# A change to a kernel

A Trainium2 kernel in Tile. Each change is traced through the code before it is run; then its result is given, and at the end why.

## The kernel

This version passes the check below. Parts that the changes do not touch are left out, as marked.

~~~python
from contextlib import ExitStack
import concourse.bass as bass
import concourse.tile as tile
from concourse import mybir
from concourse._compat import with_exitstack
from concourse.bass import ts
from concourse.masks import make_identity
F32 = mybir.dt.float32
AF = mybir.ActivationFunctionType
ALU = mybir.AluOpType
AX = mybir.AxisListType
PSUM = bass.MemoryType.PSUM
P = 128
B = 8
L = 512
E = 256
KC = E // P
TC = L // P
NS = 16
CG = P // NS
UNITS = E // CG
QR = 4
KCONV = 4
R = 64
FF = 4 * E
FC = FF // P
H = 16
DH = E // H
HP = 32
HG = P // HP
G = H // HG
EPS = 1e-5
_VECS = [
# ... lines 34 to 47 left out
_ROWS = ["ln1_g", "ln1_b", "ffn_b2"]
# ... lines 49 to 51 left out
def layernorm_stats(cx, x, name):
    nc = cx.nc
    st = cx.small.tile([P, TC, 6], F32, tag="st", name=f"st_{name}")
    mv = cx.small.tile([P, TC, 2], F32, tag="mv", name=f"mv_{name}")
    for c in range(TC):
        nc.vector.bn_stats(st[:, c, :], x[:, c, :])
    for c in range(TC):
        nc.vector.bn_aggr(mv[:, c, :], st[:, c, :])
    return mv, inv_sqrt(cx, mv[:, :, 1], 1.0, name)
def inv_sqrt(cx, v, scale, name):
    nc = cx.nc
    ve = cx.small.tile([P, TC], F32, tag="ve", name=f"ve_{name}")
    r = cx.small.tile([P, TC], F32, tag="rs", name=f"rs_{name}")
    nc.vector.tensor_scalar(ve, v, scale, EPS, ALU.mult, ALU.add)
    nc.gpsimd.tensor_tensor(r, ve, cx.neg_half[:, :TC], ALU.pow)
    return r
def normalize(cx, out, x, mv, r):
    for c in range(TC):
        cx.nc.vector.tensor_scalar(
            out[c], x[:, c, :], mv[:, c, 0:1], r[:, c : c + 1], ALU.subtract, ALU.mult
        )
def shift(cx, mv, r, name):
    nb = cx.small.tile([P, TC], F32, tag="nb", name=f"nb_{name}")
    cx.nc.vector.scalar_tensor_tensor(nb, mv[:, :, 0], -1.0, r, ALU.mult, ALU.mult)
    return nb
def normalize_act(cx, out, x, r, nb):
    for c in range(TC):
        cx.nc.scalar.activation(
            out[:, c, :], x[:, c, :], AF.Identity, bias=nb[:, c : c + 1], scale=r[:, c : c + 1]
        )
def to_channels(cx, src, k, tag, name, bufs=None):
    ps = cx.psum.tile([P, L], F32, tag=tag, name=name, bufs=bufs)
    for c in range(TC):
        cx.nc.tensor.transpose(ps[:, ts(c, P)], src[:, c, ts(k, P)], cx.ident)
    return ps
def load_a(cx, w):
# ... lines 88 to 90 left out
    a.in_proj = pool.tile([P, KC, 2 * E], F32, name="w_in")
    nc.sync.dma_start(a.in_proj, w["in_proj"].rearrange("(k p) m -> p k m", p=P))
    nc.sync.dma_start(cx.X[1], w["x"][1].rearrange("(c p) d -> p c d", p=P))
    a.x_proj = pool.tile([P, KC, R + 2 * NS], F32, name="w_x")
    nc.sync.dma_start(a.x_proj, w["x_proj"].rearrange("(k p) m -> p k m", p=P))
    a.dt_proj = pool.tile([R, E], F32, name="w_dt")
    nc.sync.dma_start(a.dt_proj, w["dt_proj"])
    a.out_proj = pool.tile([P, KC, E], F32, name="w_op")
    nc.sync.dma_start(a.out_proj, w["out_proj"].rearrange("(k p) m -> p k m", p=P))
    a.w1 = pool.tile([P, KC, FF], F32, name="w_1")
    nc.sync.dma_start(a.w1, w["w1"].rearrange("(k p) m -> p k m", p=P))
    a.w2 = pool.tile([P, FC, E], F32, name="w_2")
    nc.sync.dma_start(a.w2, w["w2"].rearrange("(k p) m -> p k m", p=P))
    for b in (2, 3, 4):
        nc.sync.dma_start(cx.X[b], w["x"][b].rearrange("(c p) d -> p c d", p=P))
    nc.gpsimd.dma_start(cx.gw, w["gates"].rearrange("g (k p) m -> p g k m", p=P))
    nc.vector.tensor_scalar_mul(cx.gw[:, 4:], cx.gw[:, 4:], 0.5)
    a.A = pool.tile([P, UNITS], F32, name="neg_a")
    nc.scalar.activation(a.A, cx.v["A_log"], AF.Exp)
    nc.vector.tensor_scalar_mul(a.A, a.A, -1.0)
    a.sum = pool.tile([P, QR, HP], F32, name="sum")
# ... lines 112 to 120 left out
def mamba_in(cx, a, t, b):
    nc, v = cx.nc, cx.v
    n = f"a{b}"
    def stats():
        t.x = cx.X[b]
        st = cx.small.tile([P, TC, 6], F32, tag="st", name=f"st_{n}")
        t.mv = cx.small.tile([P, TC, 2], F32, tag="mv_in", bufs=2, name=f"mv_{n}")
        for c in range(TC):
            nc.vector.bn_stats(st[:, c, :], t.x[:, c, :])
        for c in range(TC):
            nc.vector.bn_aggr(t.mv[:, c, :], st[:, c, :])
        ve = cx.small.tile([P, 2, TC], F32, tag="ve2", bufs=2, name=f"ve_{n}")
        t.r = cx.small.tile([P, 2, TC], F32, tag="rs2", bufs=2, name=f"rs_{n}")
        nc.vector.tensor_scalar(ve[:, 0, :], t.mv[:, :, 1], 1.0, EPS, ALU.mult, ALU.add)
        nc.vector.tensor_scalar(
            ve[:, 1, :], t.mv[:, :, 1], 1.0 + EPS, EPS * EPS, ALU.mult, ALU.add
        )
        nc.gpsimd.tensor_tensor(
            t.r.rearrange("p i c -> p (i c)"),
            ve.rearrange("p i c -> p (i c)"),
            cx.neg_half,
            ALU.pow,
        )
    def center():
        t.nb = cx.small.tile([P, TC], F32, tag="nb_u", bufs=2, name=f"nb_u_{n}")
        nc.vector.scalar_tensor_tensor(
            t.nb, t.mv[:, :, 0], -1.0, t.r[:, 0, :], ALU.mult, ALU.mult
        )
        nb = shift(cx, t.mv, t.r[:, 1, :], n)
        t.h = cx.tok.tile([P, TC, E], F32, tag="h", name=f"h_{n}")
        normalize_act(cx, t.h, t.x, t.r[:, 1, :], nb)
    def affine():
        nc.vector.tensor_mul(t.h, t.h, cx.rows3["ln1_g"])
        nc.vector.tensor_add(t.h, t.h, cx.rows3["ln1_b"])
    def square():
        t.ms = cx.small.tile([P, TC], F32, tag="ms", name=f"ms_{n}")
        sq = cx.ch.tile([P, E], F32, tag="sq", bufs=1, name=f"sq_{n}")
        for c in range(TC):
            nc.scalar.activation(sq, t.h[:, c, :], AF.Square, accum_out=t.ms[:, c : c + 1])
    def rms():
        t.rms = inv_sqrt(cx, t.ms, 1.0 / E, f"{n}_r")
    def residual():
        t.u = cx.tok.tile([P, TC, E], F32, tag="u", bufs=3, name=f"u_{n}")
        normalize_act(cx, t.u, t.x, t.r[:, 0, :], t.nb)
        nc.vector.tensor_add(t.u, t.u, t.h)
    def scale():
        for c in range(TC):
            nc.scalar.activation(
                t.h[:, c, :], t.h[:, c, :], AF.Copy, scale=t.rms[:, c : c + 1]
            )
        t.hT = cx.ch.tile([P, KC, L], F32, tag="T", bufs=3, name=f"hT_{n}")
        t.xi = cx.ch.tile([P, KC, KCONV - 1 + L], F32, tag="xi", bufs=1, name=f"xi_{n}")
        t.xc = cx.ch.tile([P, KC, L], F32, tag="xc", name=f"xc_{n}")
        t.zs = cx.ch.tile([P, KC, L], F32, tag="zs", name=f"zs_{n}")
        nc.gpsimd.memset(t.xi[:, :, 0 : KCONV - 1], 0.0)
    def turn(k):
        ps = to_channels(cx, t.h, k, "mm", f"ps_hT_{n}_{k}")
        nc.scalar.activation(t.hT[:, k, :], ps, AF.Copy, scale=v["rms_w"][:, k : k + 1])
    def proj(m):
        ps = cx.psum.tile([P, L], F32, tag="mm", name=f"ps_in_{n}_{m}")
# ... lines 181 to 195 left out
    def conv(k):
        for j in range(KCONV - 1):
            nc.vector.scalar_tensor_tensor(
                t.xc[:, k, :],
                t.xi[:, k, j : j + L],
                v["conv_w"][:, k * KCONV + j : k * KCONV + j + 1],
                t.xc[:, k, :],
                ALU.mult,
                ALU.add,
            )
    def silu_z():
        for k, ps in enumerate(t.z):
            nc.scalar.activation(t.zs[:, k, :], ps, AF.Silu)
    def silu_x():
        nc.scalar.activation(t.xc, t.xc, AF.Silu)
    def xproj():
        ps = cx.psum.tile([P, L], F32, tag="mm", name=f"ps_x_{n}")
# ... lines 213 to 220 left out
        t.dbc = cx.ch.tile([R + 2 * NS, L], F32, tag="dbc", bufs=1, name=f"dbc_{n}")
        nc.scalar.copy(t.dbc, ps[: R + 2 * NS, :])
        t.bc_d = cx.dram.tile([2 * NS, L], F32, tag="bc", name=f"bc_{n}")
        nc.sync.dma_start(t.bc_d, t.dbc[R : R + 2 * NS, :])
        t.dl = cx.ch.tile([P, KC, L], F32, tag="dl", bufs=1, name=f"dl_{n}")
        t.e = cx.tok.tile([P, KC, L], F32, tag="h", name=f"e_{n}")
    def dt(m):
        ps = cx.psum.tile([P, L], F32, tag="mm", name=f"ps_dt_{n}_{m}")
        nc.tensor.matmul(ps, a.dt_proj[:, ts(m, P)], t.dbc[:R, :], start=True, stop=True)
        bias = v["dt_b"][:, m : m + 1]
        nc.scalar.activation(t.dl[:, m, :], ps, AF.Relu, bias=bias)
        nc.scalar.activation(t.e[:, m, :], ps, AF.Abs, bias=bias)
    def rows():
        t.B = cx.bcast.tile([P, L], F32, tag="B", name=f"B_{n}")
        t.C = cx.bcast.tile([P, L], F32, tag="C", name=f"C_{n}")
        for i, to in enumerate((t.B, t.C)):
            nc.sync.dma_start(
                to, t.bc_d[i * NS : (i + 1) * NS, :].unsqueeze(0).to_broadcast([CG, NS, L])
            )
    def soft_exp():
        t.w = cx.tok.tile([P, KC, L], F32, tag="h", name=f"w_{n}")
        nc.scalar.activation(t.e, t.e, AF.Exp, scale=-1.0)
        nc.scalar.activation(t.w, t.e, AF.Identity, bias=cx.one)
    def soft_ln():
        t.ln = cx.ch.tile([P, KC, L], F32, tag="ln", bufs=1, name=f"ln_{n}")
        nc.scalar.activation(t.ln, t.w, AF.Ln)
    def soft():
        nc.vector.scalar_tensor_tensor(t.w, t.w, -1.0, t.e, ALU.add, ALU.subtract)
        nc.vector.tensor_add(t.dl, t.dl, t.ln)
        nc.vector.tensor_sub(t.dl, t.dl, t.w)
    def inputs():
        dx = cx.ch.tile([P, KC, L], F32, tag="dx", bufs=1, name=f"dx_{n}")
        nc.vector.tensor_mul(dx, t.dl, t.xc)
        for what, tile_ in (("dl", t.dl), ("dx", dx)):
            d = cx.dram.tile([KC, P, L], F32, tag=what, name=f"{what}_dram_{n}")
            nc.sync.dma_start(d.rearrange("k p l -> p k l"), tile_)
            setattr(t, what + "_d", d)
    pieces = {
        f.__name__: f
        for f in (
            stats, center, affine, square, rms, residual, scale, silu_z, silu_x, xproj, rows,
            soft_exp, soft_ln, soft, inputs,
        )
    }
    for name, f, count in (("turn", turn, KC), ("proj", proj, 2 * KC), ("conv", conv, KC), ("dt", dt, KC)):
# ... lines 266 to 268 left out
def unit_channels(u):
    return u // 16, u % 4, u // 4 % 4
def load_unit(cx, t, b, u, what):
    k, j, r = unit_channels(u)
    pair = getattr(t, what + "_rep")
    if u % 2 == 0:
        pair[u // 2] = cx.rep.tile(
            [P, 2, L], F32, tag=what, bufs=3 if what == "dl" else 2, name=f"{what}_rep_a{b}_{u}"
        )
    c0 = j * HP + r * CG
    src = getattr(t, what + "_d")[k, c0 : c0 + CG, :]
    cx.nc.sync.dma_start(
        pair[u // 2][:, u % 2, :], src.unsqueeze(1).to_broadcast([CG, NS, L])
    )
def decay(cx, a, t, b, u):
    t.da[u] = cx.psum.tile([P, L], F32, tag="da", bufs=3, name=f"da_a{b}_{u}")
    cx.nc.scalar.activation(
        t.da[u], t.dl_rep[u // 2][:, u % 2, :], AF.Exp, scale=a.A[:, u : u + 1]
    )
def increments(cx, t, b, pair):
    t.bx[pair] = cx.scan.tile([P, 2, L], F32, tag="bx", bufs=2, name=f"bx_a{b}_{pair}")
    cx.nc.gpsimd.tensor_mul(
        t.bx[pair], t.dx_rep[pair], t.B.unsqueeze(1).to_broadcast([P, 2, L])
    )
def scan_unit(cx, t, b, u):
    hs = cx.psum.tile([P, L], F32, tag="hs", bufs=1, name=f"hs_a{b}_{u}")
    cx.nc.vector.tensor_tensor_scan(hs, t.da[u], t.bx[u // 2][:, u % 2, :], 0.0, ALU.mult, ALU.add)
    t.hc[u] = cx.scan.tile([P, L], F32, tag="hc", bufs=5, name=f"hc_a{b}_{u}")
    cx.nc.vector.tensor_mul(t.hc[u], hs, t.C)
def sum_states(cx, a, t, b, quad):
    k, r = quad // QR, quad % QR
    if r == 0:
        t.y[k] = cx.psum.tile([P, L], F32, tag=f"y{k}", bufs=1, name=f"y_a{b}_{k}")
    for j in range(4):
        cx.nc.tensor.matmul(
            t.y[k][head(j), :],
            a.sum[:, r, :],
            t.hc[4 * quad + j],
            start=(r == 0),
            stop=(r == QR - 1),
        )
def mamba_out(cx, a, t, b):
    nc, v = cx.nc, cx.v
    n = f"o{b}"
    def gate_out(k):
        nc.vector.scalar_tensor_tensor(
            t.xc[:, k, :], t.xc[:, k, :], v["D"][:, k : k + 1], t.y[k], ALU.mult, ALU.add
        )
        nc.vector.tensor_mul(t.zs[:, k, :], t.zs[:, k, :], t.xc[:, k, :])
    def proj(i):
        c0 = 2 * i
        ps = cx.psum.tile([P, 2, E], F32, tag="mm", name=f"ps_op_{n}_{c0}")
# ... lines 321 to 329 left out
        nc.vector.tensor_add(t.u[:, c0 : c0 + 2, :], t.u[:, c0 : c0 + 2, :], ps)
    def bias():
        nc.gpsimd.tensor_add(t.x, t.x, cx.rows3["ffn_b2"])
    def residual():
        nc.gpsimd.tensor_add(t.x, t.x, t.u)
    def stats():
        t.mv2, t.r2 = layernorm_stats(cx, t.u, n)
    def norm():
        t.un = cx.tok.tile([P, TC, E], F32, tag="h", name=f"un_{n}")
        normalize_act(cx, t.un, t.u, t.r2, shift(cx, t.mv2, t.r2, n))
        t.h2 = cx.ch.tile([P, KC, L], F32, tag="T", bufs=3, name=f"h2_{n}")
    def turn(k):
        ps = to_channels(cx, t.un, k, "mm", f"ps_h2_{n}_{k}")
        nc.scalar.activation(
            t.h2[:, k, :],
            ps,
            AF.Identity,
            bias=v["b2"][:, k : k + 1],
            scale=v["g2"][:, k : k + 1],
        )
    def up(i):
        half, m0 = i // 4, i % 4 * 2
        if m0 == 0:
            t.f = cx.ch.tile([P, FC, L // 2], F32, tag="f", bufs=1, name=f"f_{n}_{half}")
        ps = cx.psum.tile([P, 2, L // 2], F32, tag="mm", name=f"ps_f_{n}_{i}")
# ... lines 355 to 370 left out
    def down(c):
        ps = cx.psum.tile([P, E], F32, tag="mm", name=f"ps_f2_{n}_{c}")
        for m in range(FC):
            nc.tensor.matmul(
                ps,
                t.f[:, m, ts(c % 2, P)],
                a.w2[:, m, :],
                start=(m == 0),
                stop=(m == FC - 1),
            )
        nc.vector.tensor_add(t.x[:, c, :], t.x[:, c, :], ps)
    pieces = {f.__name__: f for f in (bias, residual, stats, norm)}
    for name, f, count in (
        ("gate", gate_out, KC), ("proj", proj, 2), ("turn", turn, KC), ("up", up, 8), ("down", down, TC),
# ... lines 385 to 388 left out
GATES = (("f", 0.5), ("i", 0.5), ("g", 1.0))
WO = 3
def first_state(cx, name):
    s = cx.state.tile([P, KC, L], F32, tag="c", name=f"c_{name}_in")
    for k in range(KC):
        cx.nc.vector.tensor_copy(
            s[:, k, :], cx.twice_c[:, k : k + 1].to_broadcast([P, L])
        )
    return s
def gate(cx, n, g, m, xT, s, act, tag):
    nc = cx.nc
    ps = cx.psum.tile([P, L], F32, tag=tag, name=f"ps_{GATES[g][0]}{m}_{n}")
    for at, rhs in ((g, xT), (4 + g, s)):
# ... lines 402 to 410 left out
        act, ps, AF.Tanh, bias=cx.gate_b[:, g * KC + m : g * KC + m + 1], scale=GATES[g][1]
    )
def recurrent_step(cx, d, b, tok, tok_tag, ch, ch_tag):
# ... lines 414 to 416 left out
    def stats():
        t.x = cx.X[b]
        t.mv, t.r = layernorm_stats(cx, t.x, n)
    def norm():
        t.xn = tok.tile([P, TC, E], F32, tag=tok_tag, name=f"xn_{n}")
        normalize_act(cx, t.xn, t.x, t.r, shift(cx, t.mv, t.r, n))
    def turn(k):
        if k == 0:
            t.xT = ch.tile([P, KC, L], F32, tag=ch_tag[0], bufs=ch_tag[1], name=f"xT_{n}")
        ps = to_channels(cx, t.xn, k, cx.fill, f"ps_xT_{n}_{k}")
        nc.scalar.copy(t.xT[:, k, :], ps)
        if k == KC - 1 and d.keep:
            d.xT[b] = cx.xdram.tile([P, KC, L], F32, tag=f"xT{b}", name=f"xT_dram_{n}")
            nc.sync.dma_start(d.xT[b], t.xT)
    def product(g, m):
        if g == 0:
            t.act = [
                cx.tmp.tile([P, L], F32, tag=f"act_{what}", name=f"act_{what}{m}_{n}")
                for what, _ in GATES
            ]
        gate(cx, n, g, m, t.xT, d.s, t.act[g], cx.fill)
    def update(m):
        if m == 0:
            t.s = cx.state.tile([P, KC, L], F32, tag="c", name=f"c_{n}")
        f, i, g = t.act
        for what, by in ((f, d.s[:, m, :]), (i, g)):
            nc.vector.scalar_tensor_tensor(what, what, 1.0, by, ALU.add, ALU.mult)
        nc.vector.scalar_tensor_tensor(t.s[:, m, :], f, 0.5, i, ALU.mult, ALU.add)
        if m == KC - 1:
            d.s = t.s
    def output(i):
        if i == 0:
            t.pre = tok.tile([P, TC, E], F32, tag="pre", bufs=1, name=f"pre_{n}")
        ps = cx.psum.tile([P, 2, E], F32, tag=cx.fill, name=f"ps_o_{n}_{i}")
        for j in range(2):
            for k in range(KC):
                nc.tensor.matmul(
                    ps[:, j, :],
                    t.xT[:, k, ts(2 * i + j, P)],
                    cx.gw[:, WO, k, :],
                    start=(k == 0),
                    stop=(k == KC - 1),
                )
        nc.scalar.copy(t.pre[:, 2 * i : 2 * i + 2, :], ps)
        if i == 1:
            d.pre[b] = cx.xdram.tile([P, TC, E], F32, tag=f"pre{b}", name=f"pre_dram_{n}")
            nc.sync.dma_start(d.pre[b], t.pre)
    pieces = {f.__name__: f for f in (stats, norm)}
    for name, f, count in (("turn", turn, KC), ("update", update, KC), ("output", output, 2)):
# ... lines 466 to 471 left out
def state_output(cx, name, s, tag):
    nc = cx.nc
    cu = cx.out.tile([P, TC, E], F32, name=f"cu_{name}")
    for i in range(2):
        ps_c = cx.psum.tile([P, 2, E], F32, tag=tag, name=f"ps_cu_{name}_{i}")
# ... lines 477 to 491 left out
def step_output(cx, n, x, xT, cu):
    nc = cx.nc
    for c0 in range(0, TC, 2):
        ps_o = cx.psum.tile([P, 2, E], F32, tag="gate", name=f"ps_o_{n}_{c0}")
# ... lines 496 to 504 left out
        th = cx.out.tile([P, 2, E], F32, tag="th", bufs=2, name=f"th_{n}_{c0}")
# ... lines 506 to 508 left out
SLOTS = """
| o.gate1 q.g0 i.residual
| o.proj0 o.proj1 i.scale q.update0
| q.f1 i.turn0 i.turn1 o.stats o.bias
# ... lines 513 to 516 left out
| i.xproj o.down0
| i.dt0 i.dt1 o.down1 i.rows i.soft_exp
| c.gate0 o.up4 o.up5 o.up6 i.soft_ln
| o.up7 i.soft o.down2
| i.inputs q.g1 o.down3
| q.update1 q.output0 r.stats
| r.norm q.output1 e.stats
| r.turn0 r.turn1 e.center e.affine r.f0
| r.i0 e.square e.rms
""".strip().split("\n")
KEPT = (0, 4)
def mamba_and_recurrence(cx, a, w, d):
    nc = cx.nc
    T = [Ctx() for _ in range(B)]
    parts = {}
    for b, t in enumerate(T):
        t.da, t.hc, t.bx, t.dl_rep, t.dx_rep, t.y = {}, {}, {}, {}, {}, {}
# ... lines 534 to 536 left out
        for who, ahead, pieces in (
            ("e", 2, i), ("i", 1, i), ("c", 0, o), ("o", -1, o), ("r", -1, r), ("q", -2, r),
        ):
            parts[who, b - ahead] = pieces
    def run(b, names):
        for one in names.split():
            who, what = one.split(".")
            if (who, b) in parts:
                parts[who, b][what]()
    first = parts["i", -1]
    for what in (
        "stats center affine square rms residual scale turn0 turn1 proj0 proj1 conv0 conv1 "
        "proj2 proj3 silu_z silu_x xproj dt0 dt1 rows soft_exp soft_ln soft inputs"
    ).split():
        first[what]()
    for what, count in (("dl", 6), ("dx", 4)):
        for u in range(count):
            load_unit(cx, T[0], 0, u, what)
    run(-1, "e.stats e.center e.affine e.square e.rms")
# ... lines 556 to 558 left out
    for b in range(B + 2):
        t = T[b] if b < B else None
        after = T[b + 1] if b + 1 < B else None
        for slot, text in enumerate(SLOTS):
            early, late = text.split("|")
            if slot % 2 == 0 and (slot > 0 or b > 0):
                quad = slot // 2 - 1
                if quad >= 0:
                    if t:
                        sum_states(cx, a, t, b, quad)
                elif b <= B:
                    sum_states(cx, a, T[b - 1], b - 1, 7)
            if t:
# ... lines 572 to 576 left out
                for u in (2 * slot, 2 * slot + 1):
                    scan_unit(cx, t, b, u)
            run(b, early)
            late = late.split()
            for i in range(2):
# ... lines 582 to 586 left out
                half = len(late) // 2
                run(b, " ".join(late[half:] if i else late[:half]))
            if t:
                for what, ahead in (("dl", 6), ("dx", 4)):
                    for u in (2 * slot + ahead, 2 * slot + ahead + 1):
# ... lines 592 to 595 left out
            if slot == 14 and 2 <= b <= 4:
                old = b - 1
                cx.spilled[old] = cx.xdram.tile([P, TC, E], F32, tag=f"x{old}", name=f"x_dram_{old}")
                nc.sync.dma_start(cx.spilled[old], cx.X[old])
                cx.X[b + 3] = cx.X[old]
                nc.sync.dma_start(
                    cx.X[b + 3], w["x"][b + 3].rearrange("(c p) d -> p c d", p=P)
                )
def head(j):
    return slice(j * HP, (j + 1) * HP)
def load_attention(cx, w, pool):
    nc = cx.nc
    rows = pool.tile([P, len(_ROWS2), E], F32, name="rows2")
    nc.gpsimd.dma_start(rows, w["rows2"].partition_broadcast(P))
    for i, name in enumerate(_ROWS2):
        cx.rows[name] = rows[:, i, :]
        cx.rows3[name] = rows[:, i : i + 1, :].to_broadcast([P, TC, E])
    cx.uo = pool.tile([P, KC, E], F32, name="uo")
    nc.gpsimd.dma_start(cx.uo, w["uo"].rearrange("(k p) m -> p k m", p=P))
    nc.gpsimd.tensor_scalar_mul(cx.uo, cx.uo, 0.5)
    cx.watt = pool.tile([P, G, P], F32, name="watt")
    nc.gpsimd.dma_start(cx.watt, w["watt"].rearrange("g p m -> p g m"))
    cx.wv = pool.tile([P, G, E], F32, name="wv")
    nc.gpsimd.dma_start(cx.wv, w["wv"].rearrange("g p m -> p g m"))
    cx.ow = pool.tile([P, KC, E], F32, name="ow")
    nc.gpsimd.dma_start(cx.ow, w["ow"].rearrange("(k p) m -> p k m", p=P))
def fixed_tiles(cx):
# ... lines 623 to 625 left out
    for what in ("xp", "mp", "va0", "va1"):
        t = cx.fixed.tile([P, TC, H, HP], F32, name=what)
# ... lines 628 to 635 left out
def attention_in(cx, c, b):
# ... lines 637 to 641 left out
    def stats():
        t.mv, t.r = layernorm_stats(cx, x, n)
    def norm():
        for i in range(TC):
            nc.vector.tensor_scalar(
                xp[:, i, :, 0:DH],
                x[:, i, :].rearrange("p (h d) -> p h d", d=DH),
                t.mv[:, i, 0:1],
                t.r[:, i : i + 1],
                ALU.subtract,
                ALU.mult,
            )
        nc.gpsimd.tensor_add(x, x, cx.rows3["out_b"])
        t.xT = cx.att.tile([P, G, L], F32, tag="xT", name=f"xT_{n}")
        t.q = cx.att.tile([P, G, L], F32, tag="q", name=f"q_{n}")
        c.made[b] = t.xT, t.q
    def keys(g):
        ps = cx.psum.tile([P, L], F32, tag=cx.fill, name=f"ps_xT_{n}_{g}")
        for i in range(TC):
            nc.tensor.transpose(
                ps[:, ts(i, P)],
                xp[:, i, g * HG : (g + 1) * HG, :].rearrange("p h d -> p (h d)"),
                cx.ident,
            )
        nc.vector.tensor_copy(t.xT[:, g, :], ps)
    def queries(g):
        ps = cx.psum.tile([P, L], F32, tag=cx.fill, name=f"ps_q_{n}_{g}")
        nc.tensor.matmul(ps, cx.watt[:, g, :], t.xT[:, g, :], start=True, stop=True)
        nc.scalar.mul(t.q[:, g, :], ps, DH**-0.5)
    def vals(i):
        ps = cx.psum.tile([P, E], F32, tag=cx.fill, name=f"ps_v_{n}_{i}")
        for g in range(G):
            nc.tensor.matmul(
                ps, t.xT[:, g, ts(i, P)], cx.wv[:, g, :], start=(g == 0), stop=(g == G - 1)
            )
        nc.scalar.copy(va[:, i, :, 0:DH], ps.rearrange("p (h d) -> p h d", d=DH))
    pieces = {"stats": stats, "norm": norm}
# ... lines 679 to 684 left out
def scores(cx, name, lhs, rhs):
    pair = []
    for j0 in range(0, HG, 2):
        ps = cx.psum.tile([P, 2, L], F32, tag="two", bufs=3, name=f"{name}_{j0}")
        for i in range(2):
            rows = head(j0 + i)
            cx.nc.tensor.matmul(ps[:, i, :], lhs[rows, :], rhs[rows, :], start=True, stop=True)
        pair.append(ps)
    return pair
def row_max(cx, c, b, made, g, t):
    xT, q = made
    pair = scores(cx, f"ps_s_c{b}_{g}_{t}", q[:, g, ts(t, P)], xT[:, g, :])
    for i, ps in enumerate(pair):
        h = g * HG + 2 * i
        cx.nc.vector.tensor_reduce(
            c.mp[:, t, h : h + 2, DH], ps, AX.X, ALU.max, negate=True
        )
def take_max(cx, c, b, made, g):
    nc = cx.nc
    _, q = made
    ps = cx.psum.tile([P, L], F32, tag=cx.fill, name=f"ps_m_c{b}_{g}")
    for t in range(TC):
        nc.tensor.transpose(
            ps[:, ts(t, P)],
            c.mp[:, t, g * HG : (g + 1) * HG, :].rearrange("p h d -> p (h d)"),
            cx.ident,
        )
    nc.vector.tensor_add(q[:, g, :], q[:, g, :], ps)
def attend(cx, b, made, g, t):
    xT, q = made
    pair = scores(cx, f"ps_e_c{b}_{g}_{t}", xT[:, g, ts(t, P)], q[:, g, :])
    es = []
    for i, ps in enumerate(pair):
        e = cx.att.tile([P, 2, L], F32, tag="e", bufs=4, name=f"e_c{b}_{g}_{t}_{i}")
        cx.nc.scalar.activation(e, ps, AF.Exp)
        es.append(e)
    return es
def values(cx, c, b, g, t, es, po):
    for j in range(HG):
        cx.nc.tensor.matmul(
            po[head(j), :],
            c.va[b % 2][:, t, g * HG + j, :],
            es[j // 2][:, j % 2, :],
            start=(t == 0),
            stop=(t == TC - 1),
        )
def attention_out(cx, c, b):
# ... lines 732 to 735 left out
    def tokens(t):
        if t == 0:
            w.o = cx.att.tile([P, TC, E], F32, tag="o", bufs=1, name=f"o_{n}")
            w.o2 = cx.att.tile([P, KC, L], F32, tag="o2", bufs=1, name=f"o2_{n}")
        ps = cx.psum.tile([P, H, HP], F32, tag=cx.fill, name=f"ps_ot_{n}_{t}")
# ... lines 741 to 746 left out
        rs = cx.small.tile([P, H, 1], F32, tag="rsum", name=f"rsum_{n}_{t}")
# ... lines 748 to 752 left out
        )
    def turn(k):
        ps = to_channels(cx, w.o, k, cx.fill, f"ps_o2_{n}_{k}")
        nc.scalar.copy(w.o2[:, k, :], ps)
    def project(c0):
        ps = cx.psum.tile([P, 2, E], F32, tag=cx.fill, name=f"ps_w_{n}_{c0}")
        for i in range(2):
            for k in range(KC):
                nc.tensor.matmul(
                    ps[:, i, :],
                    w.o2[:, k, ts(c0 + i, P)],
                    cx.ow[:, k, :],
                    start=(k == 0),
                    stop=(k == KC - 1),
                )
        nc.vector.tensor_add(x[:, c0 : c0 + 2, :], x[:, c0 : c0 + 2, :], ps)
    pieces = {}
# ... lines 770 to 773 left out
    for c0 in range(0, TC, 2):
        pieces[f"project{c0 // 2}"] = lambda c0=c0: project(c0)
    return pieces
GAPS = """
# ... lines 778 to 782 left out
def late_output(cx, cu, d, b):
    nc = cx.nc
    t = Ctx()
    def load():
        t.pre = cx.att.tile([P, TC, E], F32, tag="pre", bufs=1, name=f"pre_back_{b}")
        nc.sync.dma_start(t.pre, d.pre[b])
    def add():
        nc.vector.tensor_add(t.pre, t.pre, cu)
        nc.scalar.activation(t.pre, t.pre, AF.Tanh)
        nc.vector.tensor_add(cx.X[b], cx.X[b], t.pre)
    return {"load": load, "add": add}
def attention(cx, c, d, d_b, cu):
    steps = [(b, g) for b in range(B) for g in range(G)]
    c.made, c.oT, behind = {}, {}, None
    late = [late_output(cx, cu, d_b, b) for b in range(B)]
    first = attention_in(cx, c, 0)
# ... lines 799 to 807 left out
    parts = {
        ("d", b): recurrent_step(cx, d, b, cx.att, "xn", cx.att, ("xnT", 2))
        for b in range(B)
    }
# ... lines 812 to 818 left out
    def fill(b, g, at):
        for one in GAPS[at].replace(":", " ").split():
            if one == "max":
                if (b, g) != steps[-1]:
                    b1, g1 = steps[steps.index((b, g)) + 1]
                    take_max(cx, c, b1, c.made[b1], g1)
                continue
            who, what = one.split(".")
            key = (who, b - 2 if who in "de" else b)
            if key in parts:
                parts[key][what]()
    def catch_up():
        b, g, t, es, po = behind
        values(cx, c, b, g, t, es, po)
        if t == TC - 1:
            cx.nc.vector.tensor_copy(c.oT[b][:, g, :], po)
    for at, (b, g) in enumerate(steps):
        if g == 0:
            c.oT[b] = cx.att.tile([P, G, L], F32, tag="oT", name=f"oT_c{b}")
        po = None
        for t in range(TC):
# ... lines 840 to 847 left out
            if po is None:
                po = cx.psum.tile([P, L], F32, tag="po", bufs=1, name=f"ps_o_c{b}_{g}")
# ... lines 850 to 852 left out
def stage_d_rest(cx, d, parts, out):
    for what in ("tokens0", "tokens1", "tokens2", "tokens3", "turn0", "turn1"):
        parts["o", B][what]()
    for what in ("project0", "project1"):
        parts["o", B][what]()
    for b in (B - 2, B - 1):
        for what in "stats norm turn0 turn1 f0 i0 g0 update0 f1 i1 g1 update1".split():
# ... lines 860 to 862 left out
    for b in range(B):
        xT = cx.keep.tile([P, KC, L], F32, tag="xTd", name=f"xT_back_{b}")
# ... lines 865 to 868 left out
def hybrid_kernel(ctx: ExitStack, tc: tile.TileContext, w, out):
    nc = tc.nc
    cx = Ctx()
    cx.nc = nc
    const = ctx.enter_context(tc.tile_pool(name="const", bufs=1))
    cx.small = ctx.enter_context(tc.tile_pool(name="small", bufs=4))
    cx.X = [const.tile([P, TC, E], F32, name=f"x{b}") for b in range(5)] + [None] * 3
    cx.spilled = {}
    cx.ident = const.tile([P, P], F32, name="ident")
    make_identity(nc, cx.ident)
    cx.one = const.tile([P, 1], F32, name="one")
    nc.gpsimd.memset(cx.one, 1.0)
    cx.neg_half = const.tile([P, 2 * TC], F32, name="neg_half")
    nc.gpsimd.memset(cx.neg_half, -0.5)
    nv = sum(c for _, c in _VECS)
    vecs = const.tile([P, nv], F32, name="vecs")
    nc.scalar.dma_start(vecs, w["vecs"])
    cx.v, at = {}, 0
    for name, cols in _VECS:
        cx.v[name] = vecs[:, at : at + cols]
        at += cols
    rows = const.tile([P, len(_ROWS), E], F32, name="rows")
    nc.scalar.dma_start(rows, w["rows"].partition_broadcast(P))
    cx.rows = {name: rows[:, i, :] for i, name in enumerate(_ROWS)}
    cx.rows3 = {
        name: rows[:, i : i + 1, :].to_broadcast([P, TC, E]) for i, name in enumerate(_ROWS)
    }
    cx.gw = const.tile([P, 7, KC, E], F32, name="gw")
    cx.gate_b = const.tile([P, 3 * KC], F32, name="gate_b")
    cx.twice_c = const.tile([P, KC], F32, name="twice_c")
    for g, (name, half) in enumerate((("bf", 0.5), ("bi", 0.5), ("bc", 1.0))):
        nc.vector.tensor_scalar_mul(cx.gate_b[:, g * KC : (g + 1) * KC], cx.v[name], half)
    nc.vector.tensor_scalar_mul(cx.twice_c, cx.v["in_c"], 2.0)
    def pool(stack, name, bufs, **kw):
        return stack.enter_context(tc.tile_pool(name=name, bufs=bufs, **kw))
# ... lines 904 to 910 left out
    cx.xdram = pool(ctx, "x_dram", 1, space=bass.MemoryType.DRAM)
    cx.state = pool(ctx, "state", 2)
    cx.tmp = pool(ctx, "tmp", 1)
    d_b = Ctx()
    d_b.name, d_b.keep, d_b.pre, d_b.xT = "b", False, {}, {}
    with ExitStack() as st:
        cx.wa = pool(st, "a_w", 1)
        cx.dram = pool(st, "a_dram", 2, space=bass.MemoryType.DRAM)
        cx.tok = pool(st, "a_tok", 2)
        cx.ch = pool(st, "a_ch", 2)
        cx.bcast = pool(st, "a_bcast", 2)
        cx.rep = pool(st, "a_rep", 2)
        cx.scan = pool(st, "a_scan", 2)
        cx.psum = pool(st, "a_psum", 2, space=PSUM)
        cx.fill = "mm"
# ... lines 926 to 931 left out
    for b, was in cx.spilled.items():
        cx.X[b] = back.tile([P, TC, E], F32, name=f"x_back{b}")
        nc.sync.dma_start(cx.X[b], was)
    d = Ctx()
    d.name, d.keep, d.xT, d.pre = "d", True, {}, {}
    with ExitStack() as st:
        cx.att = pool(st, "c_att", 2)
# ... lines 939 to 948 left out
        cx.keep = pool(st, "d_keep", 6)
        cx.out = pool(st, "d_out", 1)
        cx.psum = pool(st, "d_psum", 8, space=PSUM)
        cx.fill = "gate"
        stage_d_rest(cx, d, parts, out)
def lay_out(i):
    import numpy as np
    i = {k: np.asarray(v) for k, v in i.items()}
    A, F, T = "L0_attn_a_", "L0_ffn_", "L0_attn_b_"
    def cols(a):
        a = a.reshape(-1, P, *a.shape[1:])
        return np.moveaxis(a, 1, 0).reshape(P, -1)
# ... lines 961 to 1009 left out
def kernel(**inputs):
# ... lines 1011 to 1017 left out
    for name, a in lay_out(inputs).items():
        a = _np.ascontiguousarray(a)
        arrays[f"in_{name}_dram"] = a
        aps[name] = nc.dram_tensor(
            f"in_{name}_dram", a.shape, _mybir.dt.from_np(a.dtype), kind="ExternalInput"
        ).ap()
    out = nc.dram_tensor("out_0_dram", (B, L, E), F32, kind="ExternalOutput").ap()
# ... lines 1025 to 1029 left out
~~~

## The check

Each version is built for the chip and then run in the instruction-level simulator with its race detector on. The run must end, and the outputs must be finite and agree with the reference within bounds. A version can fail by a data race, a semaphore race, a deadlock, NaN or inf, wrong values, a read of memory that it has not written, or a refusal by the build. The simulator fills memory that was never written with NaN and refuses most reads of bytes that still belong to an earlier tile. Tile gives a tile its slot at its first write; tiles of one tag take their slots in the order in which the code first writes them, while other ready work may be reordered; a deadlock over slots is found when the kernel is built.

## Change 1, to the kernel above

~~~diff
--- before.py
+++ after.py
@@ -49,7 +49,7 @@
 _ROWS2 = ["bo", "out_b"]
 class Ctx:
     pass
-def layernorm_stats(cx, x, name):
+def token_stats(cx, x, name):
     nc = cx.nc
     st = cx.small.tile([P, TC, 6], F32, tag="st", name=f"st_{name}")
     mv = cx.small.tile([P, TC, 2], F32, tag="mv", name=f"mv_{name}")
@@ -57,24 +57,33 @@
         nc.vector.bn_stats(st[:, c, :], x[:, c, :])
     for c in range(TC):
         nc.vector.bn_aggr(mv[:, c, :], st[:, c, :])
-    return mv, inv_sqrt(cx, mv[:, :, 1], 1.0, name)
-def inv_sqrt(cx, v, scale, name):
-    nc = cx.nc
-    ve = cx.small.tile([P, TC], F32, tag="ve", name=f"ve_{name}")
-    r = cx.small.tile([P, TC], F32, tag="rs", name=f"rs_{name}")
-    nc.vector.tensor_scalar(ve, v, scale, EPS, ALU.mult, ALU.add)
-    nc.gpsimd.tensor_tensor(r, ve, cx.neg_half[:, :TC], ALU.pow)
+    return mv
+def inv_sqrt(cx, v, scales, name):
+    nc = cx.nc
+    n = len(scales)
+    ve = cx.small.tile([P, n, TC], F32, tag=f"ve{n}", name=f"ve_{name}")
+    r = cx.small.tile([P, n, TC], F32, tag=f"rs{n}", name=f"rs_{name}")
+    for i, (scale, eps) in enumerate(scales):
+        nc.vector.tensor_scalar(ve[:, i, :], v, scale, eps, ALU.mult, ALU.add)
+    nc.gpsimd.tensor_tensor(
+        r.rearrange("p n c -> p (n c)"),
+        ve.rearrange("p n c -> p (n c)"),
+        cx.neg_half[:, : n * TC],
+        ALU.pow,
+    )
     return r
-def normalize(cx, out, x, mv, r):
-    for c in range(TC):
-        cx.nc.vector.tensor_scalar(
-            out[c], x[:, c, :], mv[:, c, 0:1], r[:, c : c + 1], ALU.subtract, ALU.mult
-        )
-def shift(cx, mv, r, name):
-    nb = cx.small.tile([P, TC], F32, tag="nb", name=f"nb_{name}")
-    cx.nc.vector.scalar_tensor_tensor(nb, mv[:, :, 0], -1.0, r, ALU.mult, ALU.mult)
-    return nb
-def normalize_act(cx, out, x, r, nb):
+def layernorm_scales(cx, x, name, scales=((1.0, EPS),)):
+    nc = cx.nc
+    mv = token_stats(cx, x, name)
+    neg = cx.small.tile([P, TC], F32, tag="neg", name=f"neg_{name}")
+    nc.vector.tensor_scalar_mul(neg, mv[:, :, 0], -1.0)
+    r = inv_sqrt(cx, mv[:, :, 1], scales, name)
+    nb = cx.small.tile([P, len(scales), TC], F32, tag=f"nb{len(scales)}", name=f"nb_{name}")
+    for i in range(len(scales)):
+        nc.gpsimd.tensor_mul(nb[:, i, :], neg, r[:, i, :])
+    return [(r[:, i, :], nb[:, i, :]) for i in range(len(scales))]
+def normalize(cx, out, x, scales):
+    r, nb = scales
     for c in range(TC):
         cx.nc.scalar.activation(
             out[:, c, :], x[:, c, :], AF.Identity, bias=nb[:, c : c + 1], scale=r[:, c : c + 1]
@@ -104,7 +113,6 @@
     for b in (2, 3, 4):
         nc.sync.dma_start(cx.X[b], w["x"][b].rearrange("(c p) d -> p c d", p=P))
     nc.gpsimd.dma_start(cx.gw, w["gates"].rearrange("g (k p) m -> p g k m", p=P))
-    nc.vector.tensor_scalar_mul(cx.gw[:, 4:], cx.gw[:, 4:], 0.5)
     a.A = pool.tile([P, UNITS], F32, name="neg_a")
     nc.scalar.activation(a.A, cx.v["A_log"], AF.Exp)
     nc.vector.tensor_scalar_mul(a.A, a.A, -1.0)
@@ -123,32 +131,10 @@
     n = f"a{b}"
     def stats():
         t.x = cx.X[b]
-        st = cx.small.tile([P, TC, 6], F32, tag="st", name=f"st_{n}")
-        t.mv = cx.small.tile([P, TC, 2], F32, tag="mv_in", bufs=2, name=f"mv_{n}")
-        for c in range(TC):
-            nc.vector.bn_stats(st[:, c, :], t.x[:, c, :])
-        for c in range(TC):
-            nc.vector.bn_aggr(t.mv[:, c, :], st[:, c, :])
-        ve = cx.small.tile([P, 2, TC], F32, tag="ve2", bufs=2, name=f"ve_{n}")
-        t.r = cx.small.tile([P, 2, TC], F32, tag="rs2", bufs=2, name=f"rs_{n}")
-        nc.vector.tensor_scalar(ve[:, 0, :], t.mv[:, :, 1], 1.0, EPS, ALU.mult, ALU.add)
-        nc.vector.tensor_scalar(
-            ve[:, 1, :], t.mv[:, :, 1], 1.0 + EPS, EPS * EPS, ALU.mult, ALU.add
-        )
-        nc.gpsimd.tensor_tensor(
-            t.r.rearrange("p i c -> p (i c)"),
-            ve.rearrange("p i c -> p (i c)"),
-            cx.neg_half,
-            ALU.pow,
-        )
+        t.outer, t.inner = layernorm_scales(cx, t.x, n, ((1.0, EPS), (1.0 + EPS, EPS * EPS)))
     def center():
-        t.nb = cx.small.tile([P, TC], F32, tag="nb_u", bufs=2, name=f"nb_u_{n}")
-        nc.vector.scalar_tensor_tensor(
-            t.nb, t.mv[:, :, 0], -1.0, t.r[:, 0, :], ALU.mult, ALU.mult
-        )
-        nb = shift(cx, t.mv, t.r[:, 1, :], n)
-        t.h = cx.tok.tile([P, TC, E], F32, tag="h", name=f"h_{n}")
-        normalize_act(cx, t.h, t.x, t.r[:, 1, :], nb)
+        t.h = cx.tok.tile([P, TC, E], F32, tag="hh", bufs=1, name=f"h_{n}")
+        normalize(cx, t.h, t.x, t.inner)
     def affine():
         nc.vector.tensor_mul(t.h, t.h, cx.rows3["ln1_g"])
         nc.vector.tensor_add(t.h, t.h, cx.rows3["ln1_b"])
@@ -158,15 +144,16 @@
         for c in range(TC):
             nc.scalar.activation(sq, t.h[:, c, :], AF.Square, accum_out=t.ms[:, c : c + 1])
     def rms():
-        t.rms = inv_sqrt(cx, t.ms, 1.0 / E, f"{n}_r")
+        t.rms = inv_sqrt(cx, t.ms, ((1.0 / E, EPS),), f"{n}_r")
+    def outer():
+        t.u = cx.tok.tile([P, TC, E], F32, tag="u", bufs=3, name=f"u_{n}")
+        normalize(cx, t.u, t.x, t.outer)
     def residual():
-        t.u = cx.tok.tile([P, TC, E], F32, tag="u", bufs=3, name=f"u_{n}")
-        normalize_act(cx, t.u, t.x, t.r[:, 0, :], t.nb)
         nc.vector.tensor_add(t.u, t.u, t.h)
     def scale():
         for c in range(TC):
             nc.scalar.activation(
-                t.h[:, c, :], t.h[:, c, :], AF.Copy, scale=t.rms[:, c : c + 1]
+                t.h[:, c, :], t.h[:, c, :], AF.Copy, scale=t.rms[:, 0, c : c + 1]
             )
         t.hT = cx.ch.tile([P, KC, L], F32, tag="T", bufs=3, name=f"hT_{n}")
         t.xi = cx.ch.tile([P, KC, KCONV - 1 + L], F32, tag="xi", bufs=1, name=f"xi_{n}")
@@ -221,7 +208,7 @@
         t.dbc = cx.ch.tile([R + 2 * NS, L], F32, tag="dbc", bufs=1, name=f"dbc_{n}")
         nc.scalar.copy(t.dbc, ps[: R + 2 * NS, :])
         t.bc_d = cx.dram.tile([2 * NS, L], F32, tag="bc", name=f"bc_{n}")
-        nc.sync.dma_start(t.bc_d, t.dbc[R : R + 2 * NS, :])
+        nc.scalar.dma_start(t.bc_d, t.dbc[R : R + 2 * NS, :])
         t.dl = cx.ch.tile([P, KC, L], F32, tag="dl", bufs=1, name=f"dl_{n}")
         t.e = cx.tok.tile([P, KC, L], F32, tag="h", name=f"e_{n}")
     def dt(m):
@@ -241,27 +228,28 @@
         t.w = cx.tok.tile([P, KC, L], F32, tag="h", name=f"w_{n}")
         nc.scalar.activation(t.e, t.e, AF.Exp, scale=-1.0)
         nc.scalar.activation(t.w, t.e, AF.Identity, bias=cx.one)
+    def soft_rest():
+        nc.vector.scalar_tensor_tensor(t.e, t.w, -1.0, t.e, ALU.add, ALU.subtract)
+        nc.vector.tensor_sub(t.dl, t.dl, t.e)
     def soft_ln():
-        t.ln = cx.ch.tile([P, KC, L], F32, tag="ln", bufs=1, name=f"ln_{n}")
-        nc.scalar.activation(t.ln, t.w, AF.Ln)
+        nc.scalar.activation(t.w, t.w, AF.Ln)
     def soft():
-        nc.vector.scalar_tensor_tensor(t.w, t.w, -1.0, t.e, ALU.add, ALU.subtract)
-        nc.vector.tensor_add(t.dl, t.dl, t.ln)
-        nc.vector.tensor_sub(t.dl, t.dl, t.w)
-    def inputs():
-        dx = cx.ch.tile([P, KC, L], F32, tag="dx", bufs=1, name=f"dx_{n}")
-        nc.vector.tensor_mul(dx, t.dl, t.xc)
-        for what, tile_ in (("dl", t.dl), ("dx", dx)):
-            d = cx.dram.tile([KC, P, L], F32, tag=what, name=f"{what}_dram_{n}")
-            nc.sync.dma_start(d.rearrange("k p l -> p k l"), tile_)
-            setattr(t, what + "_d", d)
+        nc.vector.tensor_add(t.dl, t.dl, t.w)
+        t.dx = cx.ch.tile([P, KC, L], F32, tag="dx", bufs=1, name=f"dx_{n}")
+        nc.vector.tensor_mul(t.dx, t.dl, t.xc)
+    def store(what):
+        d = cx.dram.tile([KC, P, L], F32, tag=what, name=f"{what}_dram_{n}")
+        nc.sync.dma_start(d.rearrange("k p l -> p k l"), getattr(t, what))
+        setattr(t, what + "_d", d)
     pieces = {
         f.__name__: f
         for f in (
-            stats, center, affine, square, rms, residual, scale, silu_z, silu_x, xproj, rows,
-            soft_exp, soft_ln, soft, inputs,
+            stats, center, affine, square, rms, outer, residual, scale, silu_z, silu_x, xproj,
+            rows, soft_exp, soft_rest, soft_ln, soft,
         )
     }
+    for what in ("dl", "dx"):
+        pieces[f"store_{what}"] = lambda what=what: store(what)
     for name, f, count in (("turn", turn, KC), ("proj", proj, 2 * KC), ("conv", conv, KC), ("dt", dt, KC)):
         for i in range(count):
             pieces[f"{name}{i}"] = lambda f=f, i=i: f(i)
@@ -273,7 +261,7 @@
     pair = getattr(t, what + "_rep")
     if u % 2 == 0:
         pair[u // 2] = cx.rep.tile(
-            [P, 2, L], F32, tag=what, bufs=3 if what == "dl" else 2, name=f"{what}_rep_a{b}_{u}"
+            [P, 2, L], F32, tag=what, bufs=3, name=f"{what}_rep_a{b}_{u}"
         )
     c0 = j * HP + r * CG
     src = getattr(t, what + "_d")[k, c0 : c0 + CG, :]
@@ -290,15 +278,21 @@
     cx.nc.gpsimd.tensor_mul(
         t.bx[pair], t.dx_rep[pair], t.B.unsqueeze(1).to_broadcast([P, 2, L])
     )
-def scan_unit(cx, t, b, u):
-    hs = cx.psum.tile([P, L], F32, tag="hs", bufs=1, name=f"hs_a{b}_{u}")
-    cx.nc.vector.tensor_tensor_scan(hs, t.da[u], t.bx[u // 2][:, u % 2, :], 0.0, ALU.mult, ALU.add)
-    t.hc[u] = cx.scan.tile([P, L], F32, tag="hc", bufs=5, name=f"hc_a{b}_{u}")
-    cx.nc.vector.tensor_mul(t.hc[u], hs, t.C)
+def scan_pair(cx, t, b, pair):
+    units = (2 * pair, 2 * pair + 1)
+    hs = {}
+    for u in units:
+        hs[u] = cx.psum.tile([P, L], F32, tag="hs", name=f"hs_a{b}_{u}")
+        cx.nc.vector.tensor_tensor_scan(
+            hs[u], t.da[u], t.bx[pair][:, u % 2, :], 0.0, ALU.mult, ALU.add
+        )
+    for u in units:
+        t.hc[u] = cx.scan.tile([P, L], F32, tag="hc", bufs=6, name=f"hc_a{b}_{u}")
+        cx.nc.vector.tensor_mul(t.hc[u], hs[u], t.C)
 def sum_states(cx, a, t, b, quad):
     k, r = quad // QR, quad % QR
     if r == 0:
-        t.y[k] = cx.psum.tile([P, L], F32, tag=f"y{k}", bufs=1, name=f"y_a{b}_{k}")
+        t.y[k] = cx.psum.tile([P, L], F32, tag="y", bufs=1, name=f"y_a{b}_{k}")
     for j in range(4):
         cx.nc.tensor.matmul(
             t.y[k][head(j), :],
@@ -327,16 +321,19 @@
                     start=(k == 0),
                     stop=(k == KC - 1),
                 )
-        nc.vector.tensor_add(t.u[:, c0 : c0 + 2, :], t.u[:, c0 : c0 + 2, :], ps)
+        t.proj[c0] = ps
+    def add_proj():
+        for c0, ps in t.proj.items():
+            nc.vector.tensor_add(t.u[:, c0 : c0 + 2, :], t.u[:, c0 : c0 + 2, :], ps)
     def bias():
         nc.gpsimd.tensor_add(t.x, t.x, cx.rows3["ffn_b2"])
     def residual():
         nc.gpsimd.tensor_add(t.x, t.x, t.u)
     def stats():
-        t.mv2, t.r2 = layernorm_stats(cx, t.u, n)
+        t.scales = layernorm_scales(cx, t.u, n)
     def norm():
         t.un = cx.tok.tile([P, TC, E], F32, tag="h", name=f"un_{n}")
-        normalize_act(cx, t.un, t.u, t.r2, shift(cx, t.mv2, t.r2, n))
+        normalize(cx, t.un, t.u, t.scales[0])
         t.h2 = cx.ch.tile([P, KC, L], F32, tag="T", bufs=3, name=f"h2_{n}")
     def turn(k):
         ps = to_channels(cx, t.un, k, "mm", f"ps_h2_{n}_{k}")
@@ -378,10 +375,14 @@
                 start=(m == 0),
                 stop=(m == FC - 1),
             )
-        nc.vector.tensor_add(t.x[:, c, :], t.x[:, c, :], ps)
-    pieces = {f.__name__: f for f in (bias, residual, stats, norm)}
+        t.down[c] = ps
+    def add(c):
+        nc.vector.tensor_add(t.x[:, c, :], t.x[:, c, :], t.down[c])
+    t.proj, t.down = {}, {}
+    pieces = {f.__name__: f for f in (add_proj, bias, residual, stats, norm)}
     for name, f, count in (
-        ("gate", gate_out, KC), ("proj", proj, 2), ("turn", turn, KC), ("up", up, 8), ("down", down, TC),
+        ("gate", gate_out, KC), ("proj", proj, 2), ("turn", turn, KC), ("up", up, 8),
+        ("down", down, TC), ("add", add, TC),
     ):
         for i in range(count):
             pieces[f"{name}{i}"] = lambda f=f, i=i: f(i)
@@ -416,10 +417,10 @@
     t = Ctx()
     def stats():
         t.x = cx.X[b]
-        t.mv, t.r = layernorm_stats(cx, t.x, n)
+        t.scales = layernorm_scales(cx, t.x, n)
     def norm():
         t.xn = tok.tile([P, TC, E], F32, tag=tok_tag, name=f"xn_{n}")
-        normalize_act(cx, t.xn, t.x, t.r, shift(cx, t.mv, t.r, n))
+        normalize(cx, t.xn, t.x, t.scales[0])
     def turn(k):
         if k == 0:
             t.xT = ch.tile([P, KC, L], F32, tag=ch_tag[0], bufs=ch_tag[1], name=f"xT_{n}")
@@ -446,7 +447,7 @@
             d.s = t.s
     def output(i):
         if i == 0:
-            t.pre = tok.tile([P, TC, E], F32, tag="pre", bufs=1, name=f"pre_{n}")
+            t.pre = tok.tile([P, TC, E], F32, tag=tok_tag, name=f"pre_{n}")
         ps = cx.psum.tile([P, 2, E], F32, tag=cx.fill, name=f"ps_o_{n}_{i}")
         for j in range(2):
             for k in range(KC):
@@ -460,7 +461,7 @@
         nc.scalar.copy(t.pre[:, 2 * i : 2 * i + 2, :], ps)
         if i == 1:
             d.pre[b] = cx.xdram.tile([P, TC, E], F32, tag=f"pre{b}", name=f"pre_dram_{n}")
-            nc.sync.dma_start(d.pre[b], t.pre)
+            nc.scalar.dma_start(d.pre[b], t.pre)
     pieces = {f.__name__: f for f in (stats, norm)}
     for name, f, count in (("turn", turn, KC), ("update", update, KC), ("output", output, 2)):
         for i in range(count):
@@ -507,24 +508,56 @@
         nc.scalar.activation(th, th, AF.Tanh)
         nc.vector.tensor_add(x[:, c0 : c0 + 2, :], x[:, c0 : c0 + 2, :], th)
 SLOTS = """
-| o.gate1 q.g0 i.residual
-| o.proj0 o.proj1 i.scale q.update0
-| q.f1 i.turn0 i.turn1 o.stats o.bias
+| o.gate1 q.g0 i.residual i.rms
+| o.proj0 i.scale o.proj1 q.update0
+o.add_proj | q.f1 i.turn0 i.turn1 o.stats o.bias
 | i.proj0 o.norm i.proj1 o.residual
 | o.turn0 o.turn1 i.conv0 q.i1
 | o.up0 i.conv1 o.up1 i.proj2 i.proj3 i.silu_z
 i.silu_x | o.up2 o.up3
-| i.xproj o.down0
-| i.dt0 i.dt1 o.down1 i.rows i.soft_exp
-| c.gate0 o.up4 o.up5 o.up6 i.soft_ln
-| o.up7 i.soft o.down2
-| i.inputs q.g1 o.down3
-| q.update1 q.output0 r.stats
-| r.norm q.output1 e.stats
-| r.turn0 r.turn1 e.center e.affine r.f0
-| r.i0 e.square e.rms
+| i.xproj o.down0 e.stats
+o.add0 | i.dt0 i.dt1 o.down1 e.center i.soft_exp
+o.add1 | c.gate0 o.up4 o.up5 o.up6 i.rows i.soft_rest i.soft_ln
+| o.up7 i.soft o.down2 e.affine
+o.add2 | q.g1 o.down3 e.outer
+o.add3 | q.update1 q.output0 r.stats i.store_dl
+| r.norm q.output1 i.store_dx
+| r.turn0 r.turn1 r.f0
+| r.i0 e.square
 """.strip().split("\n")
-KEPT = (0, 4)
+LAST = """
+| o.gate1 q.g0
+| o.proj0 o.proj1 q.update0
+o.add_proj | q.f1 o.stats o.bias
+| o.norm q.i1 o.residual
+| o.turn0 o.turn1 o.up0 o.up1
+| o.up2 o.up3 o.down0
+o.add0 | o.down1 q.g1
+o.add1 | o.up4 q.update1 q.output0 o.up5
+| o.up6 o.up7 q.output1
+| c.gate0 o.down2 o.down3
+o.add2 o.add3 | r.stats
+| r.norm
+| r.turn0 r.turn1 r.f0 r.i0
+| r.g0 r.update0
+| r.f1 r.i1
+| r.g1 r.update1 r.output0 r.output1
+""".strip().split("\n")
+REST = """
+| o.gate1
+| o.proj0 o.proj1
+o.add_proj | o.stats o.bias
+| o.norm o.residual o.turn0 o.turn1
+| o.up0 o.up1 o.up2 o.up3 o.down0
+o.add0 | o.down1
+o.add1 | o.up4 o.up5 o.up6 o.up7
+| o.down2
+o.add2 | o.down3
+o.add3 | r.stats r.norm r.turn0 r.turn1
+| r.f0 r.i0 r.g0 r.update0
+| r.f1 r.i1 r.g1 r.update1
+| r.output0 r.output1
+""".strip().split("\n")
 def mamba_and_recurrence(cx, a, w, d):
     nc = cx.nc
     T = [Ctx() for _ in range(B)]
@@ -543,63 +576,67 @@
             who, what = one.split(".")
             if (who, b) in parts:
                 parts[who, b][what]()
-    first = parts["i", -1]
-    for what in (
-        "stats center affine square rms residual scale turn0 turn1 proj0 proj1 conv0 conv1 "
-        "proj2 proj3 silu_z silu_x xproj dt0 dt1 rows soft_exp soft_ln soft inputs"
-    ).split():
-        first[what]()
-    for what, count in (("dl", 6), ("dx", 4)):
-        for u in range(count):
+    run(
+        -1,
+        "i.stats e.stats i.center e.center i.affine i.square i.outer i.rms i.residual i.scale "
+        "e.affine e.outer i.turn0 i.turn1 i.proj0 i.proj1 i.conv0 i.conv1 i.proj2 i.proj3 "
+        "i.silu_z i.silu_x i.xproj i.dt0 i.dt1 i.rows i.soft_exp i.soft_rest i.soft_ln i.soft "
+        "i.store_dl i.store_dx e.square",
+    )
+    for u in range(6):
+        for what in ("dl", "dx"):
             load_unit(cx, T[0], 0, u, what)
-    run(-1, "e.stats e.center e.affine e.square e.rms")
     increments(cx, T[0], 0, 0)
     for u in range(3):
         decay(cx, a, T[0], 0, u)
-    for b in range(B + 2):
+    for b in range(B + 1):
         t = T[b] if b < B else None
         after = T[b + 1] if b + 1 < B else None
-        for slot, text in enumerate(SLOTS):
+        for slot, text in enumerate(REST if b == B else LAST if b == B - 1 else SLOTS):
             early, late = text.split("|")
-            if slot % 2 == 0 and (slot > 0 or b > 0):
-                quad = slot // 2 - 1
-                if quad >= 0:
-                    if t:
-                        sum_states(cx, a, t, b, quad)
-                elif b <= B:
+            late = late.split()
+            def sums():
+                if slot % 2 == 0 and t and slot > 0:
+                    sum_states(cx, a, t, b, slot // 2 - 1)
+                elif slot == 0 and b > 0:
                     sum_states(cx, a, T[b - 1], b - 1, 7)
+            if slot in (0, 8):
+                sums()
+            run(b, early)
             if t:
                 pair = slot + 1
                 if pair < 16:
                     increments(cx, t, b, pair)
                 elif after:
                     increments(cx, after, b + 1, 0)
-                for u in (2 * slot, 2 * slot + 1):
-                    scan_unit(cx, t, b, u)
-            run(b, early)
-            late = late.split()
+                scan_pair(cx, t, b, slot)
             for i in range(2):
                 u = 2 * slot + 3 + i
                 if t and u < UNITS:
                     decay(cx, a, t, b, u)
                 elif t and after:
                     decay(cx, a, after, b + 1, u - UNITS)
-                half = len(late) // 2
+                half = (len(late) + 1) // 2
                 run(b, " ".join(late[half:] if i else late[:half]))
+                if i == 0 and slot not in (0, 8):
+                    sums()
             if t:
-                for what, ahead in (("dl", 6), ("dx", 4)):
-                    for u in (2 * slot + ahead, 2 * slot + ahead + 1):
+                for what in ("dl", "dx"):
+                    for u in (2 * slot + 6, 2 * slot + 7):
                         if u < UNITS:
                             load_unit(cx, t, b, u, what)
                         elif after:
                             load_unit(cx, after, b + 1, u - UNITS, what)
-            if slot == 14 and 2 <= b <= 4:
+            if b == 0 and slot == 4:
+                nc.vector.tensor_scalar_mul(cx.gw[:, 4:], cx.gw[:, 4:], 0.5)
+            if slot == 15 and 2 <= b <= 4:
                 old = b - 1
                 cx.spilled[old] = cx.xdram.tile([P, TC, E], F32, tag=f"x{old}", name=f"x_dram_{old}")
                 nc.sync.dma_start(cx.spilled[old], cx.X[old])
-                cx.X[b + 3] = cx.X[old]
+            if slot == 2 and 3 <= b <= 5:
+                cx.X[b + 2] = cx.X[b - 2]
                 nc.sync.dma_start(
-                    cx.X[b + 3], w["x"][b + 3].rearrange("(c p) d -> p c d", p=P)
+                    cx.X[b + 2], w["x"][b + 2].rearrange("(c p) d -> p c d", p=P)
                 )
 def head(j):
     return slice(j * HP, (j + 1) * HP)
@@ -640,14 +677,15 @@
     xp, va = c.xp, c.va[b % 2]
     t = Ctx()
     def stats():
-        t.mv, t.r = layernorm_stats(cx, x, n)
+        t.mv = token_stats(cx, x, n)
+        t.r = inv_sqrt(cx, t.mv[:, :, 1], ((1.0, EPS),), n)
     def norm():
         for i in range(TC):
             nc.vector.tensor_scalar(
                 xp[:, i, :, 0:DH],
                 x[:, i, :].rearrange("p (h d) -> p h d", d=DH),
                 t.mv[:, i, 0:1],
-                t.r[:, i : i + 1],
+                t.r[:, 0, i : i + 1],
                 ALU.subtract,
                 ALU.mult,
             )
~~~

### Trace

1. The diff, in order:
 - `layernorm_stats` becomes `token_stats`; `inv_sqrt` takes a list of scales (tags `ve1/rs1/ve2/rs2`); `layernorm_scales` adds `neg`, `nb1/nb2`; `normalize` moves to ScalarE; `shift` and `normalize_act` go.
 - `load_a` loses the `gw[:, 4:]` halving; it returns at `b == 0 and slot == 4`.
 - `mamba_in`: `h` gets tag `hh`, `bufs=1`; `residual` splits into `outer` and `residual`; `ln` goes, `soft_rest` appears; `inputs` becomes `soft` plus `store_dl`/`store_dx`.
 - `bc_d` and `pre` stores move to `nc.scalar`.
 - `dx` reps go to 3 slots, `hc` to 6, `hs` to the pool's 2, `y` to one shared slot.
 - `mamba_out`: `add_proj` and `add0..3` are separate, so `mm` banks are held longer.
 - `pre` shares `tok_tag`; `KEPT` goes; the schedules `SLOTS`, `LAST`, `REST` are new; the X spill and reload move.
 - `attention_in` takes `t.r[:, 0, i : i + 1]`.

2. Shapes of the new statistics. `ve` is [128, n, 4]; `ve[:, i, :]` matches `mv[:, :, 1]` and `t.ms`, both [128, 4]. For n = 2 the `pow` takes 8 columns and `neg_half` has `2 * TC` = 8. The new `nc.gpsimd.tensor_mul(nb[:, i, :], neg, r[:, i, :])` has only SBUF operands, so the Trainium skill's rule that GpSimd cannot access PSUM is kept. nb = (-mean)·r, as before. `t.rms[:, 0, c : c + 1]` is [128, 1]. Correct.

3. PSUM banks in stage a: `mm` 2, `da` 3, `hs` 2, `y` 1, in all 8. The PSUM page gives 8 banks; earlier the sum was 2+3+1+2. It fits exactly.

4. Does `y` with one slot block? Quad 3 runs at slot 8, before `early`; `c.gate0` reads `y[0]` at slot 9; quad 4 first writes `y[1]` in slot 10. Quad 7 runs at slot 0 of the next trip, followed by `o.gate1`; quad 0 comes at slot 2. In `LAST`, `c.gate0` is also on slot 9. At b = 8, `t` is None and only the `slot == 0` arm of `sums` runs. No cycle.

5. Held `mm` banks. `SLOTS` slot 1: `o.proj0 i.scale o.proj1 q.update0`; scale and update0 take no `mm` tile, and slot 2 starts with `o.add_proj`. Both banks are held, then both freed before `q.f1`. `down0` ends its slot's bank use (`e.stats` takes none) and `add0` opens slot 8; `down1` is followed by `e.center i.soft_exp`, then `add1`. `down2`/`add2` and `down3`/`add3` hold one bank, leaving one for `q.g1`. `LAST` slot 9 holds `down2 down3`, released at slot 10's start. Closed by these strings.

6. `f` has one slot: half 0 is read by down0 and down1, and `up4` follows in every table (slot 9, 7, 6). Half 1 is read by down2 and down3 before the next `up0`. Fine.

7. `hc` at 6: at slot 2, units 0..3 are live and `scan_pair` writes 4 and 5 before quad 0 is summed, giving six. At slots 8 and 0 the sum goes first. At slot 14, units 24..29 are again six. `hs`: two scans fill two slots, then two multiplies empty them. `da`: at slot 0 units 0..2 are live; decay 3 follows the scan of unit 0.

8. `hh` with one slot is the sharpest question. The prologue issues `i.center e.center i.affine`: h_a1 needs the slot of h_a0, whose readers (affine, square, residual, scale, turn0, turn1) are written later. Does that deadlock? None of those consumes anything from batch 1. h_a1's first write merely waits; the rest of batch 0 is ready work and may be placed ahead. Shared tags first written after it (`sq`, `u`) list batch 0 first: `i.square` before `e.square`, `i.outer` before `e.outer`. There is no circular need. In steady state h lives from `e.center` (slot 8) to `i.turn1` (slot 2 of the next trip), and the next center is at slot 8.

9. `u`, three slots: at trip b slot 11, `e.outer` writes u_{b+2}; u_{b-1} had its last read in `o.residual` at slot 3. Tag `h`: un (slots 3 to 4), e (8 to 9), w (8 to 10). The `tok_tag` argument of stage a is left out. If it is also `h`, pre (12 to 13) and xn (13 to 14) make two at most.

10. Softplus: `soft_rest` forms e = (w-1)-e and subtracts it from dl; `soft_ln` then overwrites w with ln w; `soft` adds it. The old sum was dl + ln - ((w-1)-e). Equal up to rounding, and `soft_rest` precedes `soft_ln` in both orders.

11. Names before use. Loads for the next batch start at the end of slot 13 (2·13+6 = 32); `store_dl` ran at slot 12 and `store_dx` in slot 13's `late`. `rows` (slot 9) precedes `increments(after, ...)` at slot 15. `dx` reps: at the end of slot s pair s+3 is written and pair s was consumed at slot s-1; three slots suffice.

12. X reload: X[5] is loaded at b = 3 slot 2 into X[1]'s tile, spilled at b = 2 slot 15, after o.add3 and r.norm at slots 12 and 13. `e.stats` for batch 5 reads at b = 3 slot 7. X[6] and X[7] follow at b = 4 and 5. Right.

13. Recurrence order. q of batch 5 finishes in `LAST` (update1 slot 7) before r.f0 of batch 6 (slot 12); all of batch 6 completes there, batch 7 in `REST`. So all eight `d.pre` are stored. The `gw` halving at trip 0 precedes the first gate, r.f0 at trip 1 slot 14.

14. Space, bytes per partition: const about 38848 (`vecs` width is left out, taken near 320), state and tmp 14336, a_w 24960, tok 24576, ch 52256, bcast 8192, rep 24576, scan 20480, small about 1800. The total is near 210020 against about 212992 (208 KiB). Net growth is about 2.3 KiB: hh, a dx rep and hc add 10 KiB; ln and pre give back 8. Omitted allocations in `load_a`, `mamba_in` and `hybrid_kernel` cannot be counted, so a narrow doubt stays.

15. Omitted lines might name `KEPT` or the removed helpers; every printed caller was changed. The moved stores are plain HWDGE transfers from ACT, legal by the DMA page.

16. Forecast: no printed line leads to a failure. The riskiest new access is h_a1's write in the one `hh` slot, closed because batch 0's chain needs nothing from batch 1. The remaining risk is SBUF space. The version is expected to pass.

Verdict before the run: it passes the check (chance of passing: 78 in 100).

### Result

The version deadlocked.

~~~text
DeadlockException: Deadlock detected!
Tile h_a1_194 (needed by I-195, InstActivation from kernel.py::88) is waiting for a slot of tag 'hh' of pool 'a_tok' (bufs=1); all of that tag's slots are held by h_a0_189.
If the tiles on a line above must be live at the same time, raise bufs= for their tag or give some of them another tag.
  line 1063, in kernel: with _tile.TileContext(nc) as tc:
~~~

## Trying a fix

The message says that h_a1_194, needed by ScalarE's I-195, waits for the single `hh` slot held by h_a0_189. The changed prologue writes `i.center e.center i.affine`, so h_a1 is first written while h_a0 still has its uses in affine, square, residual, scale, turn0 and turn1 ahead. Square and scale are ScalarE activations written behind I-195; likely they are not placed past it, so h_a0 is never released. Step 8 counted on that reordering. The change's `bufs=1` and early `e.center` together set it off. A repair can put h_a1's first write after `i.turn1`, h_a0's last reader, and `e.affine` after that. A second slot would cost 4096 bytes, against about 2970 left by step 14. In `SLOTS`, `e.center` in slot 8 already follows `i.turn1` in slot 2.

~~~diff
--- before.py
+++ after.py
@@ -579,6 +579,6 @@
     run(
         -1,
-        "i.stats e.stats i.center e.center i.affine i.square i.outer i.rms i.residual i.scale "
-        "e.affine e.outer i.turn0 i.turn1 i.proj0 i.proj1 i.conv0 i.conv1 i.proj2 i.proj3 "
+        "i.stats e.stats i.center i.affine i.square i.outer i.rms i.residual i.scale "
+        "i.turn0 i.turn1 e.center e.affine e.outer i.proj0 i.proj1 i.conv0 i.conv1 i.proj2 i.proj3 "
         "i.silu_z i.silu_x i.xproj i.dt0 i.dt1 i.rows i.soft_exp i.soft_rest i.soft_ln i.soft "
         "i.store_dl i.store_dx e.square",
~~~

Every use of h_a0 now stands before h_a1's first write, so the one `hh` slot can pass on in code order. No tile or byte is added, and `e.square` still follows `e.affine`. Recounting `mm`, `y`, `hc`, `da`, `h`, `T` and `u` in code order finds none over its slots. What remains is the left-out lines that the first deadlock may have hidden. Chance of passing: 85 in 100.

The patched version passed the check.

The run confirms that the new prologue order passes the check; it was not run on a chip. The patch cures the fault. It writes batch 1's `center` and `affine` behind batch 0's work up to `i.turn1`. `e.outer` moves behind the turns too, although it touches no `hh` tile; no run tested whether that part is needed. A second `hh` slot would cost 4096 bytes, more than the about 2970 left by step 14.

## Why change 1 failed

The deciding rule combines code and message: tiles of a tag are first written in code order, and the build did not get all the later uses of the first tile past the waiting write. Two live tiles then met one slot. The message names the write and the holder, but not which uses of `h_a0` were left; that `square` and `scale` were stuck behind the write on ScalarE is inferred.

Before the change, `h` had the pool's two slots, and `e.center` ran after the whole `first` chain.

On a chip. The build stops while the instructions are being ordered, so no program exists and nothing reaches a chip.

The trace in hindsight. Step 8 found the place and decided it wrongly. It concluded "h_a1's first write merely waits; the rest of batch 0 is ready work and may be placed ahead." Permission to reorder ready work was taken as a promise that work behind a slot wait gets past it.

Step 8 did not list the engines. `normalize` issues `cx.nc.scalar.activation`, so a look at that helper beside `square` and `scale` would have shown the waiting write on the engine of two uses that its slot depends on.

The steady-state half of step 8 stands, and the patched version relies on it. Step 16 repeated the false closure and moved the remaining risk to SBUF space, which step 14 could total only for the printed allocations. The recounts in steps 3, 7, 11 and 12 agree with the printed code.

To carry over. When a change cuts a tag's slots or writes tiles of it earlier, count the tiles live in code order. Where a first write finds every slot held, look for uses of the holders written after it, above all on the engine of that write. Such a use may still be placed ahead when it is ready, but that is not promised; an order that writes it before is safe from this wait.
